# A change to a kernel

A Trainium2 kernel in Tile. Each change is traced through the code before it is run; then its result is given, and at the end why.

## The inputs

The reference program's inputs, by name, type and shape:

~~~text
x: float32 [1, 384, 384, 128]
L0_conv_norm_g: float32 [128]
L0_conv_norm_b: float32 [128]
L0_conv_Wl: float32 [128, 128]
L0_conv_bl: float32 [128]
L0_conv_Wlg: float32 [128, 128]
L0_conv_blg: float32 [128]
L0_conv_Wr: float32 [128, 128]
L0_conv_br: float32 [128]
L0_conv_Wrg: float32 [128, 128]
L0_conv_brg: float32 [128]
L0_conv_onorm_g: float32 [128]
L0_conv_onorm_b: float32 [128]
L0_conv_Wout: float32 [128, 128]
L0_conv_bout: float32 [128]
L0_conv_Wg: float32 [128, 128]
L0_conv_bg: float32 [128]
L1_conv_W_left: float32 [128, 128]
L1_conv_b_left: float32 [128]
L1_conv_W_right: float32 [128, 128]
L1_conv_b_right: float32 [128]
L1_conv_W_gate: float32 [128, 128]
L1_conv_b_gate: float32 [128]
L1_conv_W_eq: float32 [128, 128]
L1_conv_b_eq: float32 [128]
L1_conv_W_out: float32 [128, 128]
L1_conv_b_out: float32 [128]
L1_conv_ln_scale: float32 [128]
L1_conv_ln_bias: float32 [128]
~~~

## The kernel

This version passes the check below.

~~~python
from contextlib import ExitStack
import concourse.bass as bass
import concourse.tile as tile
from concourse import mybir
from concourse.masks import make_identity
from concourse._compat import with_exitstack
F32 = mybir.dt.float32
AF = mybir.ActivationFunctionType
ALU = mybir.AluOpType
PSUM = bass.MemoryType.PSUM
DRAM = bass.MemoryType.DRAM
P = 128
EPS = 1e-5
@with_exitstack
def triangle_then_gated_row_kernel(ctx: ExitStack, tc: tile.TileContext, a: dict, out: bass.AP):
    nc = tc.nc
    x = a["x"].rearrange("b i j c -> (b i) j c")
    y = out.rearrange("b i j c -> (b i) j c")
    N, _, C = x.shape
    H = a["L0_conv_Wl"].shape[1]
    assert C == P and H == P and N % P == 0
    NB = N // P
    G = 64
    NG = N // G
    XR = 8
    KEEP = 2
    RG = 4
    A = 9
    L = 4
    TR = 16
    cpool = ctx.enter_context(tc.tile_pool(name="const", bufs=1))
    dpool = ctx.enter_context(tc.tile_pool(name="scratch", bufs=1, space=DRAM))
    lr_d = dpool.tile([H, N, N, 2], F32, name="lr_d")
    core_d = dpool.tile([N, H, N], F32, name="core_d")
    rstd_d = dpool.tile([N, N], F32, name="rstd_d")
    xt_d = dpool.tile([C, N, NB, P], F32, name="xt_d")
    nd_d = dpool.tile([N, N], F32, name="nd_d")
    def seq(ins):
        return tc.keep_in_program_order(ins)
    def const(shape, name):
        return cpool.tile(shape, F32, tag=name, name=name)
    def load(dst, src, queue=nc.sync):
        seq(queue.dma_start(out=dst, in_=src))
    def column(name, queue=nc.sync):
        t = const([P, 1], "col_" + name)
        load(t, a[name].rearrange("(p o) -> p o", o=1), queue)
        return t
    def matrix(name):
        t = const([P, P], "mat_" + name)
        load(t, a[name])
        return t
    chunks = [(kb, ig, c) for kb in range(NB) for ig in range(NG) for c in range(G // XR)]
    kept = {(NB - 1, ig): None for ig in range(NG - KEEP, NG)}
    end2 = ctx.enter_context(ExitStack())
    with ExitStack() as ctx2:
        lrp = ctx2.enter_context(tc.tile_pool(name="lr", bufs=2))
        inp = [ctx2.enter_context(tc.tile_pool(name="p2in", bufs=2))]
        loaded2 = {}
        def load_h(h):
            if h < H:
                t = inp[h % 3 // 2].tile([P, NB, N, 2], F32, tag="lrh", name="lrh")
                src = lr_d[h].rearrange("(b p) i s -> p b (i s)", p=P)
                i1 = 2 * G * (NG - KEEP)
                dst = t.rearrange("p b i s -> p b (i s)")
                seq(nc.sync.dma_start(out=dst[:, :NB - 1], in_=src[:, :NB - 1]))
                seq(nc.sync.dma_start(out=dst[:, NB - 1, :i1], in_=src[:, NB - 1, :i1]))
                loaded2[h] = t
        with tc.tile_pool(name="p1x", bufs=6, side="right") as xp, \
             tc.tile_pool(name="p1w", bufs=6, side="right") as wp, \
             tc.tile_pool(name="p1s", bufs=5, side="right") as sp, \
             tc.tile_pool(name="p1z", bufs=6, side="right") as ztp, \
             tc.tile_pool(name="p1d", bufs=2, side="right") as dp, \
             tc.tile_pool(name="p1t", bufs=2, space=PSUM) as tps, \
             tc.tile_pool(name="p1p", bufs=3, space=PSUM) as pps:
            NQ = XR // 4
            AHEAD = NQ + 4
            HS = H // 8
            loaded, normed = {}, {}
            lr, full = {}, []
            def load_chunk(n, queue=nc.sync):
                if n < len(chunks):
                    kb, ig, c = chunks[n]
                    i0 = ig * G + c * XR
                    xt = xp.tile([P, XR, C], F32, tag="xt", name="xt")
                    seq(queue.dma_start(
                        out=xt, in_=x[i0:i0 + XR, kb * P:(kb + 1) * P, :].rearrange("i k c -> k i c")
                    ))
                    loaded[n] = xt
            for n in range(2):
                load_chunk(n)
            stage = lrp.tile([P, H, G, 2], F32, tag="lr", name="stage").rearrange("p h i s -> p (h i s)")
            wst, bst = stage[:, 0:4 * H], stage[:, 4 * H:8 * H]
            m1, d = stage[:, 8 * H:9 * H], stage[:, 9 * H:9 * H + 1]
            sides = ("l", "r", "lg", "rg")
            for n, w in enumerate(sides):
                load(wst[:, n * H:(n + 1) * H], a["L0_conv_W" + w], nc.scalar)
            g0, b0 = column("L0_conv_norm_g", nc.scalar), column("L0_conv_norm_b", nc.scalar)
            for n, b in enumerate(sides):
                load(bst[:, n * H:(n + 1) * H], a["L0_conv_b" + b].partition_broadcast(P), nc.scalar)
            for n in range(2, 6):
                load_chunk(n, nc.scalar)
            ident = const([P, P], "ident")
            make_identity(nc, ident)
            avg = const([P, P], "avg")
            seq(nc.vector.memset(avg, 1.0 / P))
            mhalf = const([P, 16], "mhalf")
            seq(nc.vector.memset(mhalf, -0.5))
            warm = const([P, 1], "warm")
            seq(nc.scalar.activation(warm, mhalf[:, 0:1], AF.Sigmoid))
            wz = const([P, 4 * H], "wz")
            p1 = pps.tile([P, 2, 4 * H], F32, tag="pr", name="p1")[:, 0]
            def fold():
                seq(nc.vector.tensor_sub(d, b0, g0))
                seq(nc.vector.tensor_scalar(m1, avg, d, None, ALU.mult))
                seq(nc.tensor.matmul(p1, lhsT=m1, rhs=wst, start=True, stop=True))
                seq(nc.vector.tensor_scalar(bst, bst, 1.0 / C, None, ALU.mult))
                seq(nc.vector.scalar_tensor_tensor(wst, wst, g0, bst, ALU.mult, ALU.add))
            def weights():
                for g in range(2):
                    gs = slice(g * 2 * H, (g + 1) * 2 * H)
                    seq(nc.vector.tensor_add(
                        wz[:, gs].rearrange("p (h s) -> p s h", s=2),
                        wst[:, gs].rearrange("p (s h) -> p s h", s=2),
                        p1[:, gs].rearrange("p (s h) -> p s h", s=2),
                    ))
            wc = const([P, C], "wc")
            bz = const([P, 1], "bz")
            later = []
            def after(kind, name):
                shape, view = ([P, 1], "(p o) -> p o") if kind == "col" else ([P, P], None)
                t = const(shape, kind + "_" + name)
                later.append((t, a[name].rearrange(view, o=1) if view else a[name]))
                return t
            go, bo = after("col", "L0_conv_onorm_g"), after("col", "L0_conv_onorm_b")
            wout0, bout0 = after("mat", "L0_conv_Wout"), after("col", "L0_conv_bout")
            wg0, bg0 = after("mat", "L0_conv_Wg"), after("col", "L0_conv_bg")
            wleft, bleft = after("mat", "L1_conv_W_left"), after("col", "L1_conv_b_left")
            weq, beq = after("mat", "L1_conv_W_eq"), after("col", "L1_conv_b_eq")
            wright, bright = after("mat", "L1_conv_W_right"), after("col", "L1_conv_b_right")
            wgate, bgate = after("mat", "L1_conv_W_gate"), after("col", "L1_conv_b_gate")
            wout1, bout1 = after("mat", "L1_conv_W_out"), after("col", "L1_conv_b_out")
            lns, lnb = const([P, C], "lns"), const([P, C], "lnb")
            later.append((lns, a["L1_conv_ln_scale"].partition_broadcast(P)))
            later.append((lnb, a["L1_conv_ln_bias"].partition_broadcast(P)))
            def late_weights():
                m2 = wp.tile([P, 4, C], F32, tag="z", name="m2", bufs=2)[:, 0]
                seq(nc.vector.tensor_scalar(m2, avg, go, -1.0, ALU.mult, ALU.mult))
                seq(nc.vector.tensor_add(wleft, wleft, weq))
                seq(nc.vector.tensor_add(bleft, bleft, beq))
                seq(nc.vector.tensor_scalar(lns, lns, -1.0, None, ALU.mult))
                return m2
            def late_products(m2):
                ps = tps.tile([P, 4, P], F32, tag="pt", name="pw")
                own = ((wleft, bleft), (wgate, bgate), (wright, bright))
                seq(nc.tensor.matmul(ps[:, 0], lhsT=m2, rhs=wout0, start=True, stop=True))
                seq(nc.tensor.matmul(ps[:, 1, 0:1], lhsT=wout0, rhs=bo, start=True, stop=True))
                for n, (w, b) in enumerate(own):
                    seq(nc.tensor.matmul(ps[:, 2, n:n + 1], lhsT=w, rhs=bout1, start=True, stop=True))
                seq(nc.vector.scalar_tensor_tensor(wc, wout0, go, ps[:, 0], ALU.mult, ALU.add))
                seq(nc.vector.tensor_add(bz, ps[:, 1, 0:1], bout0))
                for n, (w, b) in enumerate(own):
                    seq(nc.vector.tensor_sub(b, b, ps[:, 2, n:n + 1]))
                seq(nc.vector.tensor_scalar(bright, bright, float(N), None, ALU.mult))
            def stats(n, q, half):
                if q == 0 and half == 0:
                    normed[n] = [sp.tile(s, F32, tag=t, name=t) for t, s in
                                 (("st", [P, XR, 6]), ("mv", [P, XR, 2]), ("rs", [P, XR]), ("sd", [P, XR]))]
                st, mv, _, _ = normed[n]
                r0 = 4 * q + 2 * half
                for r in range(r0, r0 + 2):
                    seq(nc.vector.bn_stats(st[:, r, :], loaded[n][:, r, :]))
                for r in range(r0, r0 + 2):
                    seq(nc.vector.bn_aggr(mv[:, r, :], st[:, r, :]))
            def powers(n, q):
                if n == 0 or q == NQ - 1:
                    lo, hi = (4 * q if n == 0 else 0), 4 * q + 4
                    _, mv, rs, sd = normed[n]
                    mv, rs, sd = mv[:, lo:hi], rs[:, lo:hi], sd[:, lo:hi]
                    kb, ig, c = chunks[n]
                    if c == 0 and lo == 0:
                        nds[kb, ig] = dp.tile([P, G], F32, tag="nd", name="nd")
                    nd = nds[kb, ig][:, c * XR + lo:c * XR + hi]
                    seq(nc.gpsimd.tensor_scalar(sd, mv[:, :, 1], EPS, 1.0, ALU.add, ALU.mult))
                    seq(nc.gpsimd.tensor_tensor(rs, sd, mhalf[:, :hi - lo], ALU.pow))
                    seq(nc.gpsimd.tensor_tensor(sd, sd, rs, ALU.mult))
                    seq(nc.gpsimd.tensor_tensor(nd, mv[:, :, 0], sd, ALU.subtract))
            def shift(n, q):
                kb, ig, c = chunks[n]
                z = wp.tile([P, 4, C], F32, tag="z", name="z", bufs=2)
                nd = nds[kb, ig][:, c * XR + 4 * q:c * XR + 4 * q + 4]
                seq(nc.gpsimd.tensor_tensor(
                    z, loaded[n][:, 4 * q:4 * q + 4, :], nd.unsqueeze(2).to_broadcast([P, 4, C]), ALU.subtract
                ))
                return z
            def front(n, q, z):
                pt = tps.tile([P, 4, P], F32, tag="pt", name="pt")
                for r in range(4):
                    seq(nc.tensor.transpose(pt[:, r, :], z[:, r, :], ident))
                zt = zts[n, q] = ztp.tile([P, 4, P], F32, tag="zt", name="zt")
                seq(nc.scalar.copy(zt, pt))
            def store_zt(n, q):
                kb, ig, c = chunks[n]
                i0 = ig * G + c * XR + 4 * q
                seq(nc.sync.dma_start(out=xt_d[:, i0:i0 + 4, kb, :], in_=zts.pop((n, q))))
            def store_nd(kb, ig):
                pt = tps.tile([P, 4, P], F32, tag="pt", name="pt")
                seq(nc.tensor.transpose(pt[:G, 0], nds.pop((kb, ig)), ident))
                ndt = dp.tile([G, P], F32, tag="ndt", name="ndt")
                seq(nc.scalar.copy(ndt, pt[:G, 0]))
                seq(nc.sync.dma_start(out=nd_d[ig * G:(ig + 1) * G, kb * P:(kb + 1) * P], in_=ndt))
            def store_slice():
                if full:
                    kb, ig, hs, t = full.pop(0)
                    seq(nc.sync.dma_start(
                        out=lr_d[hs:hs + HS, kb * P:(kb + 1) * P, ig * G:(ig + 1) * G, :].rearrange(
                            "h k i s -> k h (i s)"),
                        in_=t[:, hs:hs + HS].rearrange("k h i s -> k h (i s)"),
                    ))
            def back(n, q, half):
                kb, ig, c = chunks[n]
                if c == 0 and q == 0 and half == 0:
                    lr[kb, ig] = lrp.tile([P, H, G, 2], F32, tag="lr", name="lr")
                t = lr[kb, ig]
                pr = pps.tile([P, 2, 4 * H], F32, tag="pr", name="pr")
                for r in range(2):
                    seq(nc.tensor.matmul(
                        pr[:, r, :], lhsT=zts[n, q][:, 2 * half + r, :], rhs=wz, start=True, stop=True
                    ))
                r0 = 4 * q + 2 * half
                rs = [normed[n][2][:, r:r + 1] for r in range(r0, r0 + 2)]
                sg = [wp.tile([P, 2 * H], F32, tag="sg", name="sg") for _ in range(2)]
                for r in range(2):
                    seq(nc.scalar.activation(sg[r], pr[:, r, 2 * H:], AF.Sigmoid, scale=rs[r]))
                for r in range(2):
                    seq(nc.vector.scalar_tensor_tensor(
                        t[:, :, c * XR + r0 + r, :],
                        pr[:, r, :2 * H].rearrange("k (h s) -> k h s", s=2),
                        rs[r],
                        sg[r].rearrange("k (h s) -> k h s", s=2),
                        ALU.mult, ALU.mult,
                    ))
                if c == G // XR - 1 and q == NQ - 1 and half == 1:
                    if (kb, ig) in kept:
                        kept[kb, ig] = t
                    else:
                        full.extend((kb, ig, hs, t) for hs in range(0, H, HS))
            steps = [(n, q) for n in range(len(chunks)) for q in range(NQ)]
            zs = {}
            nds, zts = {}, {}
            for k in range(AHEAD):
                for half in range(2):
                    stats(*steps[k], half)
                if k < AHEAD - 1:
                    powers(*steps[k])
                if k == 0:
                    fold()
                    zs[0] = shift(*steps[0])
                    front(*steps[0], zs.pop(0))
                if k == 1:
                    weights()
                    zs[1] = shift(*steps[1])
            for k, (n, q) in enumerate(steps):
                if k + 2 < len(steps):
                    zs[k + 2] = shift(*steps[k + 2])
                if k + AHEAD - 1 < len(steps):
                    powers(*steps[k + AHEAD - 1])
                for half in range(2):
                    back(n, q, half)
                    if half == 0 and k + 1 < len(steps):
                        front(*steps[k + 1], zs.pop(k + 1))
                    if k + AHEAD < len(steps):
                        stats(*steps[k + AHEAD], half)
                if q == NQ - 1:
                    del loaded[n], normed[n]
                    load_chunk(n + 6)
                    if chunks[n][2] == G // XR - 1:
                        store_nd(*chunks[n][:2])
                store_zt(n, q)
                store_slice()
                if k == 4:
                    for t, src in later:
                        load(t, src)
                if k == 20:
                    m2 = late_weights()
                if k == 21:
                    late_products(m2)
                if k == len(steps) - 2 * G // 4 + 16:
                    assert not full
                    for h in range(2):
                        load_h(h)
        spool, rp = (end2.enter_context(tc.tile_pool(name=n, bufs=b, side="right", reuse_waits="tile"))
                     for n, b in (("stats", 1), ("rstd", 2)))
        roots = {}
        def variance(b, s):
            if b not in roots:
                roots[b] = [rp.tile([P, N], F32, tag=n, name=n, bufs=c) for n, c in (("ve", NB), ("r", NB), ("m", 2))]
            ve, _, m = (w[:, s] for w in roots[b])
            seq(nc.vector.scalar_tensor_tensor(m, csum[:, b, s], 1.0 / (H * H), csum[:, b, s], ALU.mult, ALU.mult))
            seq(nc.vector.scalar_tensor_tensor(ve, csq[:, b, s], 1.0 / H, m, ALU.mult, ALU.subtract))
            seq(nc.vector.tensor_scalar(ve, ve, 0.0, EPS, ALU.max, ALU.add))
        def root(b, s=None):
            ve, r, _ = roots[b]
            seq(nc.scalar.activation(r, ve, AF.Sqrt))
        def inverse(b, s):
            _, r, m = (w[:, s] for w in roots[b])
            seq(nc.vector.reciprocal(m, r))
        def newton(b, s):
            ve, r, m = (w[:, s] for w in roots[b])
            seq(nc.vector.tensor_mul(r, m, m))
            seq(nc.vector.scalar_tensor_tensor(r, r, -0.5, ve, ALU.mult, ALU.mult))
            seq(nc.vector.scalar_tensor_tensor(r, r, 1.5, m, ALU.add, ALU.mult))
        with tc.tile_pool(name="p2r", bufs=2, side="right", reuse_waits="tile") as rrp, \
             tc.tile_pool(name="p2more", bufs=1, side="right", reuse_waits="tile") as more, \
             tc.tile_pool(name="p2out", bufs=2, side="right", reuse_waits="tile") as op, \
             tc.tile_pool(name="p2sq", bufs=1, side="right", reuse_waits="tile") as qp, \
             tc.tile_pool(name="p2ps", bufs=2, space=PSUM, reuse_waits="tile") as ps, \
             tc.tile_pool(name="p2one", bufs=1, space=PSUM, reuse_waits="tile") as ps1:
            csum = spool.tile([P, NB, N], F32, name="csum")
            csq = spool.tile([P, NB, N], F32, name="csq")
            seq(nc.vector.memset(csum, 0.0))
            seq(nc.vector.memset(csq, 0.0))
            inp.append(more)
            load_h(2)
            right = {}
            def fill(h):
                if h < H:
                    t = loaded2[h]
                    rr = right[h] = rrp.tile([P, NB, N], F32, tag="rr", name="rr")
                    i1 = G * (NG - KEEP)
                    seq(nc.gpsimd.tensor_copy(rr[:, :NB - 1], t[:, :NB - 1, :, 1]))
                    seq(nc.gpsimd.tensor_copy(rr[:, NB - 1, :i1], t[:, NB - 1, :i1, 1]))
                    for (kb, ig), lrt in kept.items():
                        i = slice(ig * G, (ig + 1) * G)
                        seq(nc.gpsimd.tensor_copy(t[:, kb, i, 0], lrt[:, h, :, 0]))
                        seq(nc.gpsimd.tensor_copy(rr[:, kb, i], lrt[:, h, :, 1]))
            fill(0)
            for h in range(H):
                fill(h + 1)
                t, rr = loaded2.pop(h), right.pop(h)
                pc = ps.tile([P, NB, 512], F32, tag="pc", name="pc")
                banks = [pc[:, ib, :N] for ib in range(NB)]
                order = [(kb, ib) for kb in range(NB) for ib in range(NB)]
                if h == H - 1:
                    banks[0] = ps1.tile([P, 512], F32, name="pc0")[:, :N]
                    order.sort(key=lambda o: o[1] > 0)
                    seq(nc.scalar.activation(warm, mhalf[:, 0:1], AF.Sqrt, scale=-1.0))
                for kb, ib in order:
                    seq(nc.tensor.matmul(
                        banks[ib], lhsT=t[:, kb, ib * P:(ib + 1) * P, 0], rhs=rr[:, kb],
                        start=(kb == 0), stop=(kb == NB - 1),
                    ))
                ct = op.tile([P, NB, N], F32, tag="ct", name="ct")
                sq = qp.tile([P, NB, N], F32, tag="sq", name="sq")
                to = core_d[:, h, :].rearrange("(b p) j -> p b j", p=P)
                if h < H - 1:
                    seq(nc.scalar.copy(ct, pc[:, :, :N]))
                    seq(nc.scalar.activation(sq, ct, AF.Square))
                    seq(nc.vector.tensor_add(csum, csum, ct))
                    seq(nc.vector.tensor_add(csq, csq, sq))
                    load_h(h + 3)
                    queue = nc.sync if h < H - 3 else nc.scalar
                    seq(queue.dma_start(out=to, in_=ct))
                else:
                    seq(nc.scalar.copy(ct[:, 0], banks[0]))
                    seq(nc.scalar.activation(sq[:, 0], ct[:, 0], AF.Square))
                    seq(nc.scalar.dma_start(out=to[:, 0], in_=ct[:, 0]))
                    seq(nc.vector.tensor_add(csum[:, 0], csum[:, 0], ct[:, 0]))
                    seq(nc.vector.tensor_add(csq[:, 0], csq[:, 0], sq[:, 0]))
                    variance(0, slice(0, N))
                    root(0)
                    inverse(0, slice(0, N))
                    newton(0, slice(0, N))
                    seq(nc.scalar.copy(ct[:, 1:], pc[:, 1:, :N]))
                    seq(nc.scalar.dma_start(out=to[:, 1:], in_=ct[:, 1:]))
                    seq(nc.gpsimd.tensor_tensor(sq[:, 1:], ct[:, 1:], ct[:, 1:], ALU.mult))
                    seq(nc.gpsimd.tensor_tensor(csum[:, 1:], csum[:, 1:], ct[:, 1:], ALU.add))
                    seq(nc.gpsimd.tensor_tensor(csq[:, 1:], csq[:, 1:], sq[:, 1:], ALU.add))
    with ExitStack() as ctx3:
        def pool(name, bufs, **kw):
            return ctx3.enter_context(tc.tile_pool(name=name, bufs=bufs, reuse_waits="tile", **kw))
        xp, fp, inp, op = pool("p3x", 6), pool("p3f", A + 4), pool("p3in", 3), pool("p3out", 3)
        wp, sp = pool("p3w", 4), pool("p3s", 4)
        lp = pool("p3l", 11)
        ps, ps2 = pool("p3ps", 4, space=PSUM), pool("p3ps2", 4, space=PSUM)
        def bank(name):
            return ps.tile([P, 512], F32, tag="bank", name=name)
        def work(name, pool=wp):
            return pool.tile([P, N], F32, tag=name, name=name)
        cols = [slice(b * P, (b + 1) * P) for b in range(NB)]
        lnsb = lns.unsqueeze(1).to_broadcast([P, NB, C])
        lnbb = lnb.unsqueeze(1).to_broadcast([P, NB, C])
        rows, yts, pair, quad, xin, xts, cin = {}, {}, {}, {}, {}, {}, {}
        def load_x(i0):
            if i0 < TR:
                xt = xin[i0] = xp.tile([P, RG, N], F32, tag="xt", name="xn")
                seq(nc.sync.dma_start(
                    out=xt.rearrange("p i (b c) -> p i b c", b=NB),
                    in_=x[i0:i0 + RG].rearrange("i (b p) c -> p i b c", p=P),
                ))
            elif i0 < N:
                xt = xts[i0] = xp.tile([P, RG, N], F32, tag="xt", name="xt")
                seq(nc.sync.dma_start(
                    out=xt.rearrange("p i j -> p (i j)"),
                    in_=nd_d[i0:i0 + RG].rearrange("i j -> (i j)").partition_broadcast(P),
                ))
        def add_x(i0):
            if TR <= i0 < N:
                seq(nc.gpsimd.dma_start(
                    out=xts[i0].rearrange("p i j -> p (i j)"),
                    in_=xt_d[:, i0:i0 + RG].rearrange("c i b k -> c (i b k)"), accum_op=ALU.add,
                ))
        def load_core(i0):
            if i0 < N:
                ct = inp.tile([P, RG, N], F32, tag="ct", name="ct")
                seq(nc.sync.dma_start(out=ct, in_=core_d[i0:i0 + RG].rearrange("i h j -> h i j")))
                rt = None
                if i0 > 0:
                    rt = inp.tile([P, RG, N], F32, tag="rt", name="rt")
                    seq(nc.sync.dma_start(
                        out=rt.rearrange("p i j -> p (i j)"),
                        in_=rstd_d[i0:i0 + RG].rearrange("i j -> (i j)").partition_broadcast(P),
                    ))
                cin[i0] = ct, rt
        firsts = list(range(0, N - 48, 8)) + list(range(N - 48, N, 4))
        group, sums, turn = {}, {}, []
        for i0, i1 in zip(firsts, firsts[1:] + [N]):
            sums[i1 + 2] = i0, i1
            for i in range(i0, i1):
                group[i] = i0, i - i0
                t = turn[-1] + 1 if i else 0
                turn.append(max(i1 + 3, t - (i0 >= N - 48 and i % 8 == 1 and t > i + 7)))
        assert turn[N - 5:] == list(range(N + 2, N + 7))
        at = {t: [i for i in range(N) if turn[i] == t] for t in range(N + 7)}
        def store_rstd(b):
            seq(nc.sync.dma_start(out=rstd_d[b * P:(b + 1) * P, :], in_=roots[b][1]))
        def front(f):
            r = rows.get(f - L)
            if r:
                pg = bank("pg")
                seq(nc.tensor.matmul(pg[:, :N], lhsT=wg0, rhs=r["xT"], start=True, stop=True))
                gT = r["gT"] = work("gT", fp)
                seq(nc.scalar.activation(gT, pg[:, :N], AF.Sigmoid, bias=bg0))
            if f < N:
                i0, n = f // RG * RG, f % RG
                if f >= TR:
                    xT = xts[i0][:, n]
                else:
                    xT = work("xT", fp)
                    pxt = ps2.tile([P, 512], F32, tag="py", name="pxt") if f < A else bank("pxt")
                    for s in cols:
                        seq(nc.tensor.transpose(pxt[:, s], xin[i0][:, n, s], ident))
                    if 4 <= f < A:
                        seq(nc.vector.tensor_copy(xT, pxt[:, :N]))
                    else:
                        seq(nc.scalar.copy(xT, pxt[:, :N]))
                rows[f] = {"xT": xT}
        def right_sums(i0, i1):
            q = quad[i0]
            pq = bank("pq")
            seq(nc.tensor.matmul(pq[:, :i1 - i0], lhsT=wright, rhs=q["tot"][:, :i1 - i0], start=True, stop=True))
            q["rsum"] = sp.tile([P, 8], F32, tag="rsum", name="rsum")
            seq(nc.vector.tensor_scalar(q["rsum"][:, :i1 - i0], pq[:, :i1 - i0], bright, None, ALU.add))
        def scale_core(i):
            ct, rt = cin[i // RG * RG]
            cs = rows[i]["cs"] = work("cs")
            if rt is None:
                pb = bank("pb")
                one = ident[:, i:i + 1].to_broadcast([P, P])
                seq(nc.tensor.matmul(pb[:, :N], lhsT=one, rhs=roots[0][1], start=True, stop=True))
                seq(nc.vector.tensor_mul(cs, ct[:, i % RG], pb[:, :N]))
            else:
                seq(nc.gpsimd.tensor_tensor(cs, ct[:, i % RG], rt[:, i % RG], ALU.mult))
        def layer0(i):
            r = rows[i]
            m, n = group[i]
            if n == 0:
                quad[m] = {"tot": sp.tile([P, 8], F32, tag="tot", name="tot")}
            pr = bank("pr")
            seq(nc.tensor.matmul(pr[:, :N], lhsT=wc, rhs=r["cs"], start=True, stop=True))
            seq(nc.vector.scalar_tensor_tensor(pr[:, :N], pr[:, :N], bz, r["gT"], ALU.add, ALU.mult))
            x1T = r["x1T"] = work("x1T", lp)
            seq(nc.vector.scalar_tensor_tensor(
                x1T, pr[:, :N], bout1, r["xT"], ALU.add, ALU.add, accum_out=quad[m]["tot"][:, n:n + 1]
            ))
        def out_matrix(i):
            wo = rows[i]["wo"] = wp.tile([P, C], F32, tag="wo", name="wo")
            m, n = group[i]
            seq(nc.scalar.activation(wo, wout1, AF.Copy, scale=quad[m]["rsum"][:, n:n + 1]))
        def gated_left(i):
            r = rows[i]
            pg2, pl = bank("pg2"), bank("pl")
            seq(nc.tensor.matmul(pg2[:, :N], lhsT=wgate, rhs=r["x1T"], start=True, stop=True))
            seq(nc.tensor.matmul(pl[:, :N], lhsT=wleft, rhs=r["x1T"], start=True, stop=True))
            g2 = work("g2")
            seq(nc.scalar.activation(g2, pg2[:, :N], AF.Sigmoid, bias=bgate))
            u = r["u"] = work("u", lp)
            seq(nc.vector.scalar_tensor_tensor(u, pl[:, :N], bleft, g2, ALU.add, ALU.mult))
        def layer1(i, py):
            r = rows[i]
            r["py"] = py
            for s in cols:
                seq(nc.tensor.matmul(py[:, s], lhsT=r["u"][:, s], rhs=r["wo"], start=True, stop=False))
                seq(nc.tensor.matmul(
                    py[:, s], lhsT=r["x1T"][:, s], rhs=ident, start=False, stop=True, is_transpose=True
                ))
        def stats1(i):
            py = rows[i]["py"]
            m, n = divmod(i, 2)
            if n == 0:
                pair[m] = [sp.tile(s, F32, tag=k, name=k) for k, s in
                           (("mv", [P, 2, NB, 2]), ("rs", [P, 2, NB]), ("nm", [P, 2, NB]))]
            mv, rs, nm = pair[m]
            st = sp.tile([P, NB, 6], F32, tag="st", name="st")
            for b in range(NB):
                seq(nc.vector.bn_stats(st[:, b, :], py[:, cols[b]]))
            for b in range(NB):
                seq(nc.vector.bn_aggr(mv[:, n, b, :], st[:, b, :]))
            if n == 1:
                seq(nc.gpsimd.tensor_scalar(rs, mv[:, :, :, 1], EPS, 1.0, ALU.add, ALU.mult))
                seq(nc.gpsimd.tensor_tensor(
                    rs, rs, mhalf[:, :2 * NB].rearrange("p (a b) -> p a b", b=NB), ALU.pow
                ))
                seq(nc.gpsimd.tensor_tensor(nm, mv[:, :, :, 0], rs, ALU.mult))
                seq(nc.gpsimd.tensor_scalar(rs, rs, -1.0, 0.0, ALU.mult, ALU.add))
        def norm1(i):
            m, n = divmod(i, 2)
            mv, rs, nm = pair[m]
            py = rows[i]["py"]
            for b, s in enumerate(cols):
                seq(nc.scalar.activation(
                    py[:, s], py[:, s], AF.Identity, bias=nm[:, n, b:b + 1], scale=rs[:, n, b:b + 1]
                ))
        def last(i):
            i0, n = i // RG * RG, i % RG
            if n == 0:
                yts[i] = op.tile([P, RG, NB, C], F32, tag="yt", name="yt")
            yt = yts[i0][:, n]
            py = rows.pop(i)["py"]
            seq(nc.vector.tensor_tensor(yt, py[:, :N].rearrange("p (b c) -> p b c", b=NB), lnsb, ALU.mult))
            seq(nc.gpsimd.tensor_tensor(yt, yt, lnbb, ALU.add))
        def store(i0):
            seq(nc.sync.dma_start(out=y[i0:i0 + RG].rearrange("i (b p) c -> p i b c", p=P), in_=yts.pop(i0)))
        for i0 in range(0, 4 * RG, RG):
            load_x(i0)
        load_core(0)
        store_rstd(0)
        load_core(RG)
        pieces = [(variance, b, s) for b in range(1, NB) for s in cols]
        pieces += [(root, b, None) for b in range(1, NB)]
        pieces += [(step, b, s) for b in range(1, NB) for step in (inverse, newton) for s in cols]
        f, fetched, added = 0, TR, TR
        for t in range(N + 3):
            while f < min(N + L, t + max(L, A - t // 3)):
                front(f)
                f += 1
            if t % RG == 0:
                load_core(t + 2 * RG)
            if t >= 2 and fetched <= f + 16:
                load_x(fetched)
                fetched += RG
            if t >= 7 and added <= f + 8:
                add_x(added)
                added += RG
            if t < N:
                scale_core(t)
            if t >= 16 and t % 3 == 0 and pieces:
                step, b, s = pieces.pop(0)
                step(b, s)
                if step is root:
                    step, b, s = pieces.pop(0)
                    step(b, s)
                if step is newton and s == cols[-1]:
                    store_rstd(b)
            done = at.get(t - 3, [])
            for i in done:
                last(i)
            if t in sums:
                right_sums(*sums[t])
            if 2 <= t < N + 2:
                layer0(t - 2)
            for i in at[t + 1]:
                if i < N - 3:
                    out_matrix(i)
            if t >= 3:
                gated_left(t - 3)
            for i in at[t]:
                layer1(i, ps2.tile([P, 512], F32, tag="py", name="py"))
                stats1(i)
            for i in at.get(t - 2, []):
                norm1(i)
            for i in done:
                if i % RG == RG - 1:
                    store(i - RG + 1)
        for i in range(N - 3, N):
            out_matrix(i)
        for i in range(N - 4, N):
            layer1(i, ps2.tile([P, 512], F32, tag="py", name="py") if i == N - 4 else bank("py"))
        last(N - 7)
        for i in range(N - 4, N):
            stats1(i)
            if i < N - 2:
                norm1(i - 2)
                last(i - 2)
        for i in range(N - 4, N):
            norm1(i)
            last(i)
            if i == N - 4:
                store(N - 8)
            seq(nc.sync.dma_start(
                out=y[i].rearrange("(b p) c -> p b c", p=P), in_=yts[N - RG][:, i % RG]
            ))
_INS = [
    "x",
    "L0_conv_norm_g", "L0_conv_norm_b", "L0_conv_Wl", "L0_conv_bl", "L0_conv_Wlg", "L0_conv_blg",
    "L0_conv_Wr", "L0_conv_br", "L0_conv_Wrg", "L0_conv_brg", "L0_conv_onorm_g", "L0_conv_onorm_b",
    "L0_conv_Wout", "L0_conv_bout", "L0_conv_Wg", "L0_conv_bg",
    "L1_conv_W_left", "L1_conv_b_left", "L1_conv_W_right", "L1_conv_b_right", "L1_conv_W_gate",
    "L1_conv_b_gate", "L1_conv_W_eq", "L1_conv_b_eq", "L1_conv_W_out", "L1_conv_b_out",
    "L1_conv_ln_scale", "L1_conv_ln_bias",
]
def kernel(**inputs):
    import numpy as np
    import concourse.bacc as bacc
    from concourse.bass_utils import run_bass_kernel_spmd
    nc = bacc.Bacc("TRN2", target_bir_lowering=False, num_devices=1)
    arrays, aps = {}, {}
    for name in _INS:
        v = np.ascontiguousarray(inputs[name])
        arrays[f"in_{name}_dram"] = v
        aps[name] = nc.dram_tensor(f"in_{name}_dram", v.shape, mybir.dt.from_np(v.dtype), kind="ExternalInput").ap()
    out = nc.dram_tensor("out_0_dram", inputs["x"].shape, F32, kind="ExternalOutput").ap()
    with tile.TileContext(nc, schedule_with_timeline_sim=True) as tc:
        triangle_then_gated_row_kernel(tc, aps, out)
    r = run_bass_kernel_spmd(nc, [arrays], core_ids=[0])
    return r.results[0]["out_0_dram"]
~~~

## The check

Each version is built for the chip and then run in the instruction-level simulator with its race detector on. The run must end, and the outputs must be finite and agree with the reference within bounds. A version can fail by a data race, a semaphore race, a deadlock, NaN or inf, wrong values, a read of memory that it has not written, or a refusal by the build. The simulator fills memory that was never written with NaN and refuses most reads of bytes that still belong to an earlier tile. Tile gives a tile its slot at its first write; tiles of one tag take their slots in the order in which the code first writes them, while other ready work may be reordered; a deadlock over slots is found when the kernel is built. The race detector takes semaphore waits and drains, with what follows from them, as order. Queue order serves between TensorE's matmuls and transposes, except in the row-tile case below; on another engine it does not order a compute instruction's write after an earlier compute instruction's read, whatever the distance. It also counts as data races, when nothing orders them, two engines on one PSUM bank and 32-partition quadrant, reads included; two matmuls from different row tiles of one tiling mode into one bank and quadrant; and two Pool instructions in which different Q7 cores both read or both write the same 16 partitions, the cores being counted from each operand's start partition. A wait on an engine's compute instruction covers its earlier compute instructions. Most reads of SBUF or PSUM bytes last written under another tensor's name are refused, padding included.

## Change 1, to the kernel above

~~~diff
--- before.py
+++ after.py
@@ -421,16 +421,16 @@
                         in_=rstd_d[i0:i0 + RG].rearrange("i j -> (i j)").partition_broadcast(P),
                     ))
                 cin[i0] = ct, rt
-        firsts = list(range(0, N - 48, 8)) + list(range(N - 48, N, 4))
+        firsts = list(range(0, N - 48, 8)) + list(range(N - 48, N - 8, 4)) + list(range(N - 8, N, 2))
         group, sums, turn = {}, {}, []
         for i0, i1 in zip(firsts, firsts[1:] + [N]):
             sums[i1 + 2] = i0, i1
             for i in range(i0, i1):
                 group[i] = i0, i - i0
                 t = turn[-1] + 1 if i else 0
-                turn.append(max(i1 + 3, t - (i0 >= N - 48 and i % 8 == 1 and t > i + 7)))
-        assert turn[N - 5:] == list(range(N + 2, N + 7))
-        at = {t: [i for i in range(N) if turn[i] == t] for t in range(N + 7)}
+                turn.append(max(i1 + 3, t - (i0 >= N - 48 and i % 8 == 1 and t > i + 7 or i in (N - 7, N - 5))))
+        assert turn[N - 8:] == [N - 1, N - 1, N, N, N + 1, N + 2, N + 3, N + 4]
+        at = {t: [i for i in range(N) if turn[i] == t] for t in range(N + 5)}
         def store_rstd(b):
             seq(nc.sync.dma_start(out=rstd_d[b * P:(b + 1) * P, :], in_=roots[b][1]))
         def front(f):
@@ -503,9 +503,11 @@
                 seq(nc.tensor.matmul(
                     py[:, s], lhsT=r["x1T"][:, s], rhs=ident, start=False, stop=True, is_transpose=True
                 ))
+        def place(i):
+            return (i, 0) if i >= N - 2 else divmod(i, 2)
         def stats1(i):
             py = rows[i]["py"]
-            m, n = divmod(i, 2)
+            m, n = place(i)
             if n == 0:
                 pair[m] = [sp.tile(s, F32, tag=k, name=k) for k, s in
                            (("mv", [P, 2, NB, 2]), ("rs", [P, 2, NB]), ("nm", [P, 2, NB]))]
@@ -515,15 +517,17 @@
                 seq(nc.vector.bn_stats(st[:, b, :], py[:, cols[b]]))
             for b in range(NB):
                 seq(nc.vector.bn_aggr(mv[:, n, b, :], st[:, b, :]))
-            if n == 1:
+            if i >= N - 2:
+                mv, rs, nm = mv[:, :1], rs[:, :1], nm[:, :1]
+            if n == 1 or i >= N - 2:
                 seq(nc.gpsimd.tensor_scalar(rs, mv[:, :, :, 1], EPS, 1.0, ALU.add, ALU.mult))
                 seq(nc.gpsimd.tensor_tensor(
-                    rs, rs, mhalf[:, :2 * NB].rearrange("p (a b) -> p a b", b=NB), ALU.pow
+                    rs, rs, mhalf[:, :rs.shape[1] * NB].rearrange("p (a b) -> p a b", b=NB), ALU.pow
                 ))
                 seq(nc.gpsimd.tensor_tensor(nm, mv[:, :, :, 0], rs, ALU.mult))
                 seq(nc.gpsimd.tensor_scalar(rs, rs, -1.0, 0.0, ALU.mult, ALU.add))
         def norm1(i):
-            m, n = divmod(i, 2)
+            m, n = place(i)
             mv, rs, nm = pair[m]
             py = rows[i]["py"]
             for b, s in enumerate(cols):
@@ -537,7 +541,8 @@
             yt = yts[i0][:, n]
             py = rows.pop(i)["py"]
             seq(nc.vector.tensor_tensor(yt, py[:, :N].rearrange("p (b c) -> p b c", b=NB), lnsb, ALU.mult))
-            seq(nc.gpsimd.tensor_tensor(yt, yt, lnbb, ALU.add))
+            engine = nc.gpsimd if i < N - 1 else nc.vector
+            seq(engine.tensor_tensor(yt, yt, lnbb, ALU.add))
         def store(i0):
             seq(nc.sync.dma_start(out=y[i0:i0 + RG].rearrange("i (b p) c -> p i b c", p=P), in_=yts.pop(i0)))
         for i0 in range(0, 4 * RG, RG):
@@ -579,8 +584,7 @@
             if 2 <= t < N + 2:
                 layer0(t - 2)
             for i in at[t + 1]:
-                if i < N - 3:
-                    out_matrix(i)
+                out_matrix(i)
             if t >= 3:
                 gated_left(t - 3)
             for i in at[t]:
@@ -591,21 +595,17 @@
             for i in done:
                 if i % RG == RG - 1:
                     store(i - RG + 1)
-        for i in range(N - 3, N):
-            out_matrix(i)
-        for i in range(N - 4, N):
-            layer1(i, ps2.tile([P, 512], F32, tag="py", name="py") if i == N - 4 else bank("py"))
-        last(N - 7)
-        for i in range(N - 4, N):
-            stats1(i)
-            if i < N - 2:
-                norm1(i - 2)
-                last(i - 2)
+        out_matrix(N - 1)
+        for i in range(N - 2, N):
+            layer1(i, bank("py"))
+        last(N - 6)
+        stats1(N - 2)
+        last(N - 5)
+        stats1(N - 1)
+        store(N - 8)
         for i in range(N - 4, N):
             norm1(i)
             last(i)
-            if i == N - 4:
-                store(N - 8)
             seq(nc.sync.dma_start(
                 out=y[i].rearrange("(b p) c -> p b c", p=P), in_=yts[N - RG][:, i % RG]
             ))
~~~

### Trace

1. Hunks in order.
 - `firsts` splits the last eight rows into groups of two. This touches `group`, `sums` and the tags `tot` and `rsum`.
 - `turn` gains a reduction for rows N-7 and N-5, and the assert and the range of `at` change.
 - `place` gives rows N-2 and N-1 their own `pair` entries.
 - `stats1` narrows `mv`, `rs`, `nm` for those rows and computes on them at once.
 - `norm1` indexes through `place`.
 - `last` moves the final add of row N-1 to `nc.vector`.
 - The main loop's `out_matrix` loses its guard.
 - The epilogue is rewritten: rows N-2 and N-1 use `bank("py")`, and N-4 and N-3 now take `ps2` slots inside the loop.

2. Groups. `firsts` ends ..., N-16, N-12, N-8, N-6, N-4, N-2. The first trips are unaffected: group 0..7 has i1 = 8, so turn[0] = 11, turn[1] = 12, and so on as i+11. The assert in the passing code gives turn[N-5] = N+2, and N-8..N-5 formed one group there with floor i1+3 = N-1.

3. Turns near the end, by hand.
 - From i+11, one turn is saved at each of N-47, N-39, N-31 and N-23, giving i+7. For N-15, t = N-8 and i+7 = N-8, so `t > i + 7` is false.
 - Hence turn[N-12] = N-5, turn[N-11] = N-4, turn[N-10] = N-3, turn[N-9] = N-2.
 - N-8: floor N-3, t = N-1, so N-1. N-7: t = N less one, N-1.
 - N-6: floor N-1, t = N, so N. N-5: t = N+1 less one, so N.
 - N-4: floor N+1, t = N+1. N-3: N+2. N-2: N+3. N-1: N+4.
 This equals the new assert, so the build goes past it, and `range(N + 5)` covers every turn.

4. Does each row's `rsum` exist before `out_matrix`? `sums[i1 + 2]` runs `right_sums` before `out_matrix` in the same trip, and `out_matrix(i)` runs at turn-1 >= i1+2. For N-2 that is t = N+2, where `sums[N + 2]` also runs. Row N-1 follows after the loop. `tot` of the last group is complete at t = N+1 through `layer0(N-1)`. Closed by the floor `i1 + 3`.

5. Are `x1T` and `u` ready for `layer1`? `gated_left(i)` runs at i+3. N-5 has turn N against N-2; N-1 has `gated_left` at N+2 and `layer1` afterwards. Ready.

6. Small tiles of `sp`, four bufs. The `tot` tile of group N-2, first written at t = N, reuses that of group N-12, read by `right_sums` at t = N-6. The `rsum` tile of N-2, at t = N+2, reuses that of N-12, last read at t = N-3. The `pair` tiles of N-1 reuse those of pair N-6, whose `norm1` is at t = N+2, before the epilogue's `stats1(N - 1)`. No cycle among these.

7. Narrowed statistics. For N-2 and N-1, n = 0 and `mv[:, :1]` reads what `bn_aggr(mv[:, n, b, :], ...)` wrote for n = 0. The second half is never written and, through `rs[:, :1]`, never read. `mhalf[:, :rs.shape[1] * NB]` has NB columns, matching. The keys N-2 and N-1 do not meet keys i//2 < N/2. Nothing unwritten is read here.

8. PSUM slots of tag `py` in `ps2`: `pool("p3ps2", 4, space=PSUM)`, four slots. A row takes a slot at `layer1(i)`, at t = turn[i], and its last access is the read in `last(i)`, called from `done = at.get(t - 3, [])`, at t = turn[i]+3. Within a trip `last` comes before `layer1`. So row i reuses row i-4's slot in code order only if turn[i-4]+3 <= turn[i].
 - Middle, N-47: turn N-37; N-51 has N-40, and N-40+3 = N-37. Meets it exactly.
 - N-46: N-36 against N-39+3 = N-36. Meets it.
 - N-8: N-1 against N-5+3 = N-2. Meets it.
 - N-7: N-1 against N-4+3 = N-1. Meets it.
 - N-6: N against N-3+3 = N. Meets it.
 - N-5: N against N-2+3 = N+1. Misses by one trip.

9. Is that miss a mere delay? At t = N, `done` is at[N-3] = [N-10], so one slot is freed and N-6 takes it. The live tiles are then N-9, N-8, N-7, N-6. `layer1(N-5)` in the same trip needs a fifth. The slot it must get is that of N-9, the oldest, whose remaining accesses are `norm1(N-9)` (ScalarE, later in trip N) and `tensor_tensor(yt, py[...], lnsb, ALU.mult)` in `last(N-9)` on VectorE, in trip N+1.
 N-8 and N-7 are freed at N+2, later still, so no other slot helps.

10. Can VectorE reach `last(N-9)` first? In trip N the code issues, right after the matmuls, `stats1(N-5)`, whose `seq(nc.vector.bn_stats(st[:, b, :], py[:, cols[b]]))` reads the N-5 tile. Both it and the multiply in `last(N-9)` go through `seq`, which returns `tc.keep_in_program_order(ins)`. The name says program order on the engine, so `bn_stats` of N-5 stands ahead of the N-9 multiply. The Trainium skill's PSUM page says ScalarE, VectorE and GpSimdE queues are strict FIFO, so a waiting head blocks what follows it.
 The ring is therefore: `layer1(N-5)` on TensorE waits for the slot of N-9; the slot waits for `last(N-9)` on VectorE; that stands behind `bn_stats` of N-5; and that waits for `layer1(N-5)`. ScalarE can do `norm1(N-9)`, which does not break the ring.

11. Could `ps2` have spare room? Its other user is `pxt` for `f < A`, early only. `ps` and `ps2` hold four 2 KiB banks each, all eight of PSUM, and the loop uses `ps2.tile` for every row of `at[t]`, N-5 included. No relief. Earlier, the duplicated turns at N-47, N-39, N-31, N-23 left four live tiles at most because one trip of slack existed; the consecutive pairs N-8/N-7 and N-6/N-5 use it up twice.

12. Remaining places. `store(N - 8)` follows `last(N - 5)`; `yts` of N-4 is made at `last(N - 4)`; row N-1's add on VectorE has both inputs in SBUF at partition 0. None of these faults.

13. Forecast. The only fault found is the slot ring over `py` at trip N, and it depends on no timing because `seq` fixes VectorE's order. The order check and the arithmetic of values hold otherwise. The cycle should be met at build time, as a deadlock over slots.

Verdict before the run: it deadlocks (chance of passing: 4 in 100).

### Result

The version deadlocked.

~~~text
DeadlockException: Deadlock detected!
Tile py_33620 (needed by I-33621, InstMatmult from kernel.py::502) is waiting for a slot of tag 'py' (without tag= or offset=, a tile's tag is its name) of pool 'p3ps2' (bufs=4); all of that tag's slots are held by py_33493, py_33539, py_33556, py_33603.
If the tiles on a line above must be live at the same time, raise bufs= for their tag or give some of them another tag.
  line 632, in kernel: with tile.TileContext(nc, schedule_with_timeline_sim=True) as tc:
~~~

## Trying a fix

Steps 8 to 11 found this fault. py_33620 is row N-5's tile; py_33493, py_33539, py_33556 and py_33603 are rows N-9 to N-6, holding all four slots of `p3ps2`. N-5 needs a PSUM bank outside them, which tag `bank` of `ps` can spare.

~~~diff
--- before.py
+++ after.py
@@ -589,5 +589,5 @@
                 gated_left(t - 3)
             for i in at[t]:
-                layer1(i, ps2.tile([P, 512], F32, tag="py", name="py"))
+                layer1(i, bank("py") if i == N - 5 else ps2.tile([P, 512], F32, tag="py", name="py"))
                 stats1(i)
             for i in at.get(t - 2, []):
~~~

With N-5 elsewhere, N-4 finds N-9 released and N-3 finds N-8 and N-7 released. The new risk is tag `bank`: N-5 holds one of four until the epilogue, beside `pr`, `pg2`, `pl` in trip N+1, `pq`, `pg2`, `pl` in N+2, then rows N-2 and N-1. That is at most four. It would fail only if slots had to be reused in strict rotation, where `pq` would wait for N-5; the message speaks of all slots being held. Chance of passing: 85 in 100.

The patched version passed the check.

The run confirms that row N-5 in tag `bank` removes the ring without creating another; nothing was run on a chip. The patch cures the fault and keeps the change's turns. It gives up one of the four `bank` slots from trip N until the epilogue's `last(N - 5)`. The cause's "needs a PSUM bank outside them" is too strong: writing N-5 a trip later, after `last(N-9)`, would also meet step 8's rule.

## Why change 1 failed

Four slots of tag `py` require `turn[i-4] + 3 <= turn[i]` of each row that reuses the slot of the row four before it. The rule follows from the code's order and the check's slot rule.

Before the change, late rows kept `turn[i] = i + 7`, which meets it. The change gives N-9 the turn N-2 and N-5 the turn N, and N-2+3 = N+1 is later than N.

On a chip. The build stops while the instructions are being ordered, so no program exists and nothing reaches a chip.

The trace in hindsight. Steps 8 to 10 decided it, and they hold: the slot that N-5 needs at N is freed at N+1, and VectorE's order closes the ring.

Step 6 is false where it says "The `pair` tiles of N-1 reuse those of pair N-6". The last five pair allocations are N-8, N-6, N-4, N-2 and N-1, so with four buffers N-1 reuses pair N-8, whose last `norm1` is in trip N+1. Its conclusion of no cycle there still stands.

Step 10 takes the meaning of `tc.keep_in_program_order` from its name; its body is not printed. The deadlock supports that reading.

Step 8 stops at N-5 and leaves out N-4, which breaks the same rule: its trip is N+1, while `last(N-8)` comes in trip N+2. So step 13 is false where it says that the order check holds otherwise. The patched version covers N-4 too: with N-5 out of the tag, N-4 can take the slot of N-9, which `last(N-9)` frees earlier in trip N+1.

Step 11's "No relief" holds only while the loop takes all its `py` tiles from `ps2`. The four banks of `ps` had room for one more row at the end.

To carry over. When a software pipeline's schedule doubles up trips, count at each first write the earlier tiles of the tag that still have a use later in code order, especially where doubled trips come close together. With fewer than `bufs` of them a slot can come free in code order, whichever tile held it. With `bufs` of them the new tile must wait for one of those later uses, and that is a deadlock when each of them stands, on an engine kept in program order, behind an instruction that needs the new tile.
